# A change to a kernel

A Trainium2 kernel in raw Bass. Each change is traced through the code before it is run; then its result is given, and at the end why.

## The inputs

From the reference program:

~~~python
kernel_name = 'mk_flamingo_gated_d4_seqx_r4_73cd3e'
~~~

The reference program's inputs, by name, type and shape:

~~~text
x: float32 [16, 128, 256]
ctx_1024: float32 [16, 128, 256]
mask_BxSxS2_ik1: int32 [16, 128, 128]
g_xattn: float32 [4]
g_ffn: float32 [4]
L0_ffn_norm1_w: float32 [256]
L0_ffn_Wq: float32 [256, 256]
L0_ffn_Wk: float32 [256, 64]
L0_ffn_Wv: float32 [256, 64]
L0_ffn_Wo: float32 [256, 256]
L0_ffn_norm2_w: float32 [256]
L0_ffn_router_w: float32 [256, 8]
L0_ffn_router_b: float32 [8]
L0_ffn_W1: float32 [8, 256, 1024]
L0_ffn_b1: float32 [8, 1024]
L0_ffn_W2: float32 [8, 256, 1024]
L0_ffn_b2: float32 [8, 1024]
L0_ffn_W3: float32 [8, 1024, 256]
L0_ffn_b3: float32 [8, 256]
L1_xattn_Wq: float32 [256, 256]
L1_xattn_bq: float32 [256]
L1_xattn_Wk: float32 [256, 256]
L1_xattn_bk: float32 [256]
L1_xattn_Wv: float32 [256, 256]
L1_xattn_bv: float32 [256]
L1_xattn_Wo: float32 [256, 256]
L1_xattn_bo: float32 [256]
L1_ffn_sg_w: float32 [512, 256]
L1_ffn_su_w: float32 [512, 256]
L1_ffn_sd_w: float32 [256, 512]
L1_ffn_router_w: float32 [8, 256]
L1_ffn_routing_bias: float32 [8]
L1_ffn_wg: float32 [8, 512, 256]
L1_ffn_wu: float32 [8, 512, 256]
L1_ffn_wd: float32 [8, 256, 512]
L2_xattn_w_sim: float32 [768]
L2_xattn_b_sim: float32 [1]
L2_xattn_W_qv: float32 [1024, 256]
L2_xattn_b_qv: float32 [256]
L2_ffn_clip_x: float32 [1]
L2_ffn_clip_down: float32 [1]
L2_ffn_w_gate: float32 [704, 256]
L2_ffn_w_up: float32 [704, 256]
L2_ffn_w_down: float32 [256, 704]
L3_xattn_gamma: float32 [256]
L3_xattn_beta: float32 [256]
L3_ffn_Wg: float32 [4, 256]
L3_ffn_bg: float32 [4]
L3_ffn_Wi: float32 [1024, 256]
L3_ffn_Wo: float32 [256, 1024]
L3_ffn_A: float32 [4, 4, 256]
L3_ffn_B: float32 [4, 1024, 4]
~~~

## The kernel

This version passes the check below. Parts that the changes do not touch are left out, as marked.

~~~python
from contextlib import ExitStack
import numpy as np
import concourse.bass as bass
from concourse import mybir
ALU = mybir.AluOpType
ACT = mybir.ActivationFunctionType
AX = mybir.AxisListType.X
F32 = mybir.dt.float32
BF16 = mybir.dt.bfloat16
F32R = mybir.dt.float32r
I32 = mybir.dt.int32
U32 = mybir.dt.uint32
B, S, D = 16, 128, 256
# ... lines 14 to 55 left out
def build(nc, I, out):
# ... lines 57 to 71 left out
    with top:
# ... lines 73 to 81 left out
        PS = top.enter_context(nc.psum_tensor("PS", [P, NB, BANK], F32))
# ... lines 83 to 379 left out
        def attention_core(tag, QT, KT, V, AO, groups, causal):
            with ExitStack() as c:
                ER, PR, KR = 4, 2, 3
                KBD = sb_in(c, f"{tag}_KBD", [P, KR, 4, P])
                E = sb_in(c, f"{tag}_E", [P, ER, 2 * BANK])
                PT = sb_in(c, f"{tag}_PT", [P, PR, 2 * BANK])
                NM = sb_in(c, f"{tag}_NM", [P, ER, 8])
                RD = sb_in(c, f"{tag}_RD", [P, 2, NH])
                CM = sb_in(c, f"{tag}_CM", [P, 4, P], BF16)
                OS = sb_in(c, f"{tag}_OS", [P, BANK])
                names_ = ("cm", "kbd", "s", "max", "shifted", "exp", "turned", "pt", "pv", "rd", "ao", "clear", "os", "rows")
                (s_cm, s_kbd, s_s, s_max, s_shift, s_exp, s_turn, s_pt, s_pv, s_rd, s_ao, s_clear, s_os, s_row) = (
                    sem(f"{tag}_{n}") for n in names_)
                bank = lambda h, half: PS[:, 2 * (h % 2) + half, :]
                both = lambda h: PS[:, 2 * (h % 2):2 * (h % 2) + 2, :].rearrange("p u (g s) -> p (u g) s", s=P)
                TP = PS[:, 4:6, :].rearrange("p u n -> p (u n)")
                OT = PS[:, 6, :]
                O = PS[:, 7, :].rearrange("p (h e) -> p h e", e=32)
                STEPS = 2 * B
                with nc.Block() as block:
                    @block.gpsimd
                    def _(pool):
                        for h in range(STEPS):
                            b, chunk = h // 2, h % 2
                            if h >= KR:
                                pool.wait_ge(s_s, h - KR + 1)
                            nc.gpsimd.tensor_tensor(
                                KBD[:, h % KR, :, :],
                                KT[:, chunk, b * S:(b + 1) * S].rearrange("p (o s) -> p o s", o=1)
                                .broadcast_to([P, 4, S]),
                                CONST[:, C_HEAD:C_HEAD + 4].rearrange("p (h o) -> p h o", o=1)
                                .broadcast_to([P, 4, S]),
                                ALU.mult).then_inc(s_kbd, 1)
                    @block.tensor
                    def _(pe):
                        if causal:
                            pe.wait_ge(s_cm, 1)
                        def scores(h):
                            b, chunk = h // 2, h % 2
                            pe.wait_ge(s_kbd, h + 1)
                            if h >= 2:
                                pe.wait_ge(s_shift, h - 1)
                            if causal:
                                for half in range(2):
                                    nc.tensor.matmul(bank(h, half), IDB[:, :], CM[:, :, :], start=True, stop=False)
                            for half in range(2):
                                rows = slice(64 * half, 64 * half + 64)
                                ins = nc.tensor.matmul(bank(h, half), QT[rows, chunk, b * S:(b + 1) * S],
                                                       KBD[rows, h % KR, :, :], start=not causal, stop=True)
                            ins.then_inc(s_s, 1)
                        def turn(h):
                            pe.wait_ge(s_exp, h + 1)
                            if h >= 1:
                                pe.wait_ge(s_pt, h)
                            for n in range(8):
                                ins = nc.tensor.transpose(TP[:, n * P:(n + 1) * P],
                                                          E[:, h % ER, n * P:(n + 1) * P], IDENT)
                            ins.then_inc(s_turn, 1)
                        def values(h):
                            b, chunk = h // 2, h % 2
                            pe.wait_ge(s_pt, h + 1)
                            if h == 0:
                                pe.wait_ge(s_clear, 1)
                            if chunk == 0 and b >= 1:
                                pe.wait_ge(s_os, b)
                            for n in range(8):
                                head, slot, at = 8 * chunk + n, 2 * chunk + n // 4, 32 * (n % 4)
                                ins = nc.tensor.matmul(OT[at:at + DH + 1, slot * P:(slot + 1) * P],
                                                       V[:, b, head * groups // NH, :],
                                                       PT[:, h % PR, n * P:(n + 1) * P],
                                                       start=True, stop=True, skip_group_check=True)
                            ins.then_inc(s_pv, 1)
                        def turn_rows(b):
                            pe.wait_ge(s_os, b + 1)
                            if b >= 1:
                                pe.wait_ge(s_ao, b)
                            for slot in range(4):
                                ins = nc.tensor.transpose(PS[:, 7, slot * P:(slot + 1) * P],
                                                          OS[:, slot * P:(slot + 1) * P], IDENT)
                            ins.then_inc(s_row, 1)
# ... lines 460 to 471 stand in the diff
                        if causal:
                            nc.vector.tensor_copy(
                                CM[:, :, :], CONST[:, C_CAUSAL:C_CAUSAL + P].rearrange("p (o s) -> p o s", o=1)
                                .broadcast_to([P, 4, P])).then_inc(s_cm, 1)
                        def largest(h):
                            dve.wait_ge(s_s, h + 1)
                            nc.vector.tensor_reduce(NM[:, h % ER, :], both(h), AX, ALU.max, negate=True).then_inc(s_max, 1)
                        def shift(h):
                            dve.wait_ge(s_max, h + 1)
                            if h >= ER:
                                dve.wait_ge(s_turn, h - ER + 1)
                            nc.vector.tensor_tensor(
                                E[:, h % ER, :].rearrange("p (g s) -> p g s", s=P), both(h),
                                NM[:, h % ER, :].rearrange("p (g o) -> p g o", o=1).broadcast_to([P, 8, P]),
                                ALU.add).then_inc(s_shift, 1)
                        def sums(b):
                            dve.wait_ge(s_row, b + 1)
                            nc.vector.reciprocal(RD[:, b % 2, :], O[:, :, DH]).then_inc(s_rd, 1)
                        def norm(b):
                            dve.wait_ge(s_rd, b + 1)
                            nc.vector.tensor_tensor(
                                AO[:, b, :].rearrange("p (h e) -> p h e", e=DH), O[:, :, 0:DH],
                                RD[:, b % 2, :].rearrange("p (h o) -> p h o", o=1).broadcast_to([P, NH, DH]),
                                ALU.mult).then_inc(s_ao, 1)
                        for h in range(STEPS):
                            largest(h)
                            if h % 2 == 0 and h >= 6:
                                sums((h - 6) // 2)
                            shift(h)
                            if h % 2 == 0 and h >= 6:
                                norm((h - 6) // 2)
                        for b in range((STEPS - 8) // 2 + 1, B):
                            sums(b)
                            norm(b)
                    @block.scalar
                    def _(act):
                        def copy(h):
                            act.wait_ge(s_turn, h + 1)
                            if h >= PR:
                                act.wait_ge(s_pv, h - PR + 1)
                            nc.scalar.copy(PT[:, h % PR, :], TP).then_inc(s_pt, 1)
                        def columns(b):
                            act.wait_ge(s_pv, 2 * b + 2)
# ... lines 515 to 525 stand in the diff
                                                     scale=DH ** -0.5).then_inc(s_exp, 1)
        def l0_attention():
            layernorm("l0a_ln", rms=True, have_stats=True)
            with ExitStack() as c:
                new_zt(c)
                AO = sb_in(c, "l0a_AO", [P, B, D])
                with ExitStack() as c2:
                    V = sb_in(c2, "l0a_V", [P, B, NG, DH + 1])
                    QT = sb_in(c2, "l0a_QT", [P, KD, T])
                    KT = sb_in(c2, "l0a_KT", [P, KD, T])
                    with ExitStack() as c3:
                        W = sb_in(c3, "l0a_W", [P, KD, 2 * D + NG * DH])
                        XR = AO
                        with ExitStack() as c4:
                            ZS = sb_in(c4, "l0a_ZS", [P, B, D])
                            TMP = sb_in(c4, "l0a_TMP", [P, 2, B, P])
                            N1 = sb_in(c4, "l0a_N1", [P, D])
                            CS = sb_in(c4, "l0a_CS", [P, 4, P])
                            s_w, s_n, s_cs, s_zs, s_za, s_p, s_q, s_xr, s_tr, s_td, s_ta = (
                                sem(f"l0a_{n}") for n in ("w", "norm_w", "tables", "zs_dve", "zs_act", "prod",
                                                          "prod_pool", "xr", "xr_turned", "zt_dve", "zt_act"))
                            with nc.Block() as block:
                                @block.sync
                                def _(sp):
                                    sp.dma_start(N1[:, :], I["norm1_rows"]).then_inc(s_n, 16)
                                    at = 0
                                    for w, n in (("L0_ffn_Wq", D), ("wk_rep", D), ("L0_ffn_Wv", NG * DH)):
                                        sp.dma_start(W[:, :, at:at + n],
                                                     I[w].rearrange("(k p) n -> p k n", p=P)).then_inc(s_w, 16)
                                        at += n
                                    sp.wait_ge(s_w, 48)
                                    sp.wait_ge(s_ctxT, 16)
                                HB = B // 2
                                half = lambda h: slice(h * HB, (h + 1) * HB)
                                parity = lambda h, par: (ZS[:, half(h), :]
                                                         .rearrange("p b (i two) -> p b two i", two=2)[:, :, par, :])
                                table = lambda n: (CS[:, n, :].rearrange("p (o i) -> p o i", o=1)
                                                   .broadcast_to([P, HB, P]))
                                @block.vector
                                def _(dve):
                                    dve.wait_ge(s_n, 16)
                                    we = N1[:, :].rearrange("p (i two) -> p two i", two=2)
                                    for n, (tab, par) in enumerate(((C_COS, 0), (C_SIN, 1), (C_SIN, 0), (C_COS, 1))):
                                        nc.vector.tensor_tensor(CS[:, n, :], CONST[:, tab:tab + P], we[:, par, :],
                                                                ALU.mult).then_inc(s_cs, 1)
                                    for b in range(0, B, 2):
                                        nc.vector.tensor_scalar(ZS[:, b, :], Z[:, b, :], SMALL[:, 3, b:b + 1], None,
                                                                ALU.mult).then_inc(s_zs, 1)
                                    dve.wait_ge(s_cs, 4)
                                    def products(h):
                                        dve.wait_ge(s_za, (h + 1) * HB // 2)
                                        dve.wait_ge(s_zs, (h + 1) * HB // 2)
                                        for out, par, n in ((XR[:, half(h), 0:P], 0, 0), (XR[:, half(h), P:D], 0, 2),
                                                            (TMP[:, 1, half(h), :], 1, 3)):
                                            nc.vector.tensor_tensor(out, parity(h, par), table(n), ALU.mult).then_inc(s_p, 1)
                                    def sums(h):
                                        dve.wait_ge(s_p, 3 * (h + 1))
                                        nc.vector.tensor_tensor(XR[:, half(h), P:D], XR[:, half(h), P:D],
                                                                TMP[:, 1, half(h), :], ALU.add).then_inc(s_xr, 1)
                                        dve.wait_ge(s_q, h + 1)
                                        nc.vector.tensor_tensor(XR[:, half(h), 0:P], XR[:, half(h), 0:P],
                                                                TMP[:, 0, half(h), :], ALU.subtract).then_inc(s_xr, 1)
                                    products(0)
                                    products(1)
                                    sums(0)
                                    sums(1)
                                    for i in range(6, B // 2):
                                        dve.wait_ge(s_tr, i + 1)
                                        nc.vector.tensor_copy(pair_target(ZT, i), pair_bank(i, F32)).then_inc(s_td, 1)
                                @block.scalar
                                def _(act):
                                    for b in range(1, B, 2):
                                        nc.scalar.mul(ZS[:, b, :], Z[:, b, :], SMALL[:, 3, b:b + 1]).then_inc(s_za, 1)
                                    for i in range(6):
                                        act.wait_ge(s_tr, i + 1)
                                        nc.scalar.copy(pair_target(ZT, i), pair_bank(i, F32)).then_inc(s_ta, 1)
                                @block.gpsimd
                                def _(pool):
                                    pool.wait_ge(s_cs, 4)
                                    for h in range(2):
# ... lines 606 to 707 left out
        def l1_queries(QT, WO, BO):
            GR, GB = 4, 4
            with ExitStack() as c:
# ... lines 711 to 720 left out
                with nc.Block() as block:
# ... lines 722 to 771 left out
                    def _(act):
# ... lines 773 to 781 left out
                        def columns(g):
                            for i in (2 * g, 2 * g + 1):
                                act.wait_ge(s_tr, i + 1)
                                nc.scalar.copy(pair_target(ZT, i), pair_bank(i % 4, F32)).then_inc(s_zt, 1)
# ... lines 786 to 791 left out
                        for g in range(GR):
# ... lines 793 to 796 left out
                            columns(g)
# ... lines 798 to 1152 left out
        def expert_tiles(tag, weights, TAB, fill=None, place=None):
# ... lines 1154 to 1163 left out
            with ExitStack() as c:
# ... lines 1165 to 1209 left out
                with nc.Block(no_gpsimd_drain=True) as block:
# ... lines 1211 to 1235 left out
                    def _(pe):
                        def turn(i, j):
                            pe.wait_ge(s_row[j % 2], 16 * R * (i + j // 2 + 1))
                            if begun(i, j, 2):
                                pe.wait_ge(s_cl, 2 * i + j - 1)
                            for k in range(KD):
                                for r in range(R):
                                    ins = nc.tensor.transpose(tb(j)[:, (k * R + r) * P:(k * R + r + 1) * P],
                                                              ROW[:, j % 2, r, k * P:(k + 1) * P], IDENT)
                            ins.then_inc(s_turn, 1)
# ... lines 1246 to 1278 left out
                        def tile(i, j):
                            for f in range(NF):
# ... lines 1281 to 1283 left out
                                if f == NF // 2 and exists(i, j + 1):
                                    turn(i, j + 1)
# ... lines 1286 to 1288 left out
                        turn(0, 0)
# ... lines 1290 to 1814 left out
        def l2_attention():
            HEAD = 4
            LAG = 10
            GROUP = 4
            with ExitStack() as c:
# ... lines 1820 to 1852 left out
                STEPS = B + LAG + 1
# ... lines 1854 to 1856 left out
                with nc.Block() as block:
# ... lines 1858 to 1864 left out
                    def _(pe):
# ... lines 1866 to 1872 left out
                        def turn(b):
                            normalised(pe, b)
                            if b >= 2:
                                pe.wait_ge(s_zt, b - 1)
                            for k in range(KD):
                                ins = nc.tensor.transpose(zbank(b)[:, k, :], Z[:, b, k * P:(k + 1) * P], IDENT)
                            ins.then_inc(s_tr, 1)
# ... lines 1880 to 1944 left out
                        for t in range(STEPS):
                            if t < B:
                                turn(t)
# ... lines 1948 to 1989 left out
                    def _(act):
# ... lines 1991 to 2028 left out
                        for t in range(STEPS):
# ... lines 2030 to 2046 left out
                    def _(dve):
# ... lines 2048 to 2051 left out
                        def columns(b):
                            dve.wait_ge(s_tr, b + 1)
                            nc.vector.tensor_copy(ZT[:, :, tok(b)], zbank(b)).then_inc(s_zt, 1)
# ... lines 2055 to 2099 left out
                        for t in range(STEPS):
                            if t % 2 == 0 and t + 2 < B:
                                normalise(t + 2)
                            if t < B:
                                columns(t)
# ... lines 2105 to 2362 left out
        def l3_attention():
            HEAD, PARTS = 4, 4
            PB = B // PARTS
            with ExitStack() as c:
# ... lines 2367 to 2386 left out
                STEPS = B + 6
                def both(eng, b, even, odd):
                    eng.wait_ge(odd if b % 2 else even, b // 2 + 1)
                with nc.Block() as block:
# ... lines 2391 to 2397 left out
                    def _(pe):
                        def turn(b):
                            both(pe, b, s_zd, s_za)
                            if b >= 2:
                                both(pe, b - 2, s_ztd, s_zta)
                            for k in range(KD):
                                ins = nc.tensor.transpose(zbank(b)[:, k, :], Z[:, b, k * P:(k + 1) * P], IDENT)
                            ins.then_inc(s_tr, 1)
# ... lines 2406 to 2425 left out
                        for t in range(STEPS):
                            if t < B:
                                turn(t)
# ... lines 2429 to 2435 left out
                    def _(act):
# ... lines 2437 to 2443 left out
                        def columns(b):
                            act.wait_ge(s_tr, b + 1)
                            nc.scalar.copy(ZT[:, :, tok(b)], zbank(b)).then_inc(s_zta, 1)
# ... lines 2447 to 2457 left out
                        for t in range(STEPS):
                            if t % 2 and t + 2 < B:
                                normalise(t + 2)
                            if t % 2 and t < B:
                                columns(t)
# ... lines 2463 to 2482 left out
                    def _(dve):
# ... lines 2484 to 2492 left out
                        def columns(b):
                            dve.wait_ge(s_tr, b + 1)
                            nc.vector.tensor_copy(ZT[:, :, tok(b)], zbank(b)).then_inc(s_ztd, 1)
# ... lines 2496 to 2521 left out
                        for t in range(STEPS):
                            if t % 2 == 0 and t + 2 < B:
                                normalise(t + 2)
                            if t % 2 == 0 and t < B:
                                columns(t)
# ... lines 2527 to 2545 left out
        def l3_ffn():
# ... lines 2547 to 2553 left out
            with ExitStack() as c:
# ... lines 2555 to 2604 left out
                with nc.Block() as block:
# ... lines 2606 to 2618 left out
                    def _(pe):
                        def turn(i):
                            pe.wait_ge(s_zd, i + 1)
                            pe.wait_ge(s_za, i + 1)
                            if i >= 2:
                                pe.wait_ge(s_zta if i % 2 else s_ztd, i // 2)
                            for k in range(KD):
                                for j in range(2):
                                    ins = nc.tensor.transpose(turn_bank(i)[:, k, j, :],
                                                              Z[:, 2 * i + j, k * P:(k + 1) * P], IDENT)
                            ins.then_inc(s_tr, 1)
# ... lines 2630 to 2692 left out
                        turn(0)
                        turn(1)
                        logits(0, 0, FIRST)
                        for i in range(2, pairs):
                            turn(i)
# ... lines 2698 to 2717 left out
                    def _(act):
# ... lines 2719 to 2725 left out
                        def columns(i):
                            act.wait_ge(s_tr, i + 1)
                            nc.scalar.copy(pair_target(ZT, i), turn_bank(i)).then_inc(s_zta, 1)
# ... lines 2729 to 2759 left out
                        columns(1)
# ... lines 2761 to 2764 left out
                        columns(3)
                        exponential(0)
                        cols_high(0)
                        columns(5)
                        columns(7)
# ... lines 2770 to 2819 left out
                    def _(dve):
# ... lines 2821 to 2825 left out
                        def columns(i):
                            dve.wait_ge(s_tr, i + 1)
                            nc.vector.tensor_copy(pair_target(ZT, i), turn_bank(i)).then_inc(s_ztd, 1)
# ... lines 2829 to 2921 left out
                        columns(0)
# ... lines 2923 to 2927 left out
                        columns(2)
                        softmax(0)
                        columns(4)
                        order(0)
                        columns(6)
# ... lines 2933 to 3044 left out
~~~

## The check

Each version is built for the chip and then run in the instruction-level simulator with its race detector on. The run must end, and the outputs must be finite and agree with the reference within bounds. A version can fail by a data race, a semaphore race, a deadlock, NaN or inf, wrong values, a read of memory that it has not written, or a refusal by the build. The simulator fills memory that was never written with NaN and refuses most reads of bytes that still belong to an earlier tile. The race detector takes semaphore waits and drains, with what follows from them, as order. Queue order serves between TensorE's matmuls and transposes, except in the row-tile case below; on another engine it does not order a compute instruction's write after an earlier compute instruction's read, whatever the distance. It also counts as data races, when nothing orders them, two engines on one PSUM bank and 32-partition quadrant, reads included; two matmuls from different row tiles of one tiling mode into one bank and quadrant; and two Pool instructions in which different Q7 cores both read or both write the same 16 partitions, the cores being counted from each operand's start partition. A wait on an engine's compute instruction covers its earlier compute instructions. Most reads of SBUF or PSUM bytes last written under another tensor's name are refused, padding included.

## Change 1, to the kernel above

~~~diff
--- before.py
+++ after.py
@@ -460,12 +460,12 @@
                         for h in range(STEPS + 5):
                             if h < STEPS:
                                 scores(h)
-                            if h >= 5 and h % 2 == 1:
-                                turn_rows((h - 5) // 2)
-                            if 2 <= h < STEPS + 2:
-                                turn(h - 2)
+                            if h >= 6 and h % 2 == 0:
+                                turn_rows((h - 6) // 2)
                             if 3 <= h < STEPS + 3:
-                                values(h - 3)
+                                turn(h - 3)
+                            if 4 <= h < STEPS + 4:
+                                values(h - 4)
                     @block.vector
                     def _(dve):
                         nc.vector.memset(OT, 0.0).then_inc(s_clear, 1)
@@ -515,11 +515,11 @@
                             if b >= 1:
                                 act.wait_ge(s_row, b)
                             nc.scalar.copy(OS[:, :], OT).then_inc(s_os, 1)
-                        for h in range(STEPS + 5):
-                            if h >= 5 and h % 2 == 1:
-                                columns((h - 5) // 2)
+                        for h in range(STEPS + 4):
                             if 2 <= h < STEPS + 2:
                                 copy(h - 2)
+                            if h >= 4 and h % 2 == 0:
+                                columns((h - 4) // 2)
                             if h < STEPS:
                                 act.wait_ge(s_shift, h + 1)
                                 nc.scalar.activation(E[:, h % ER, :], E[:, h % ER, :], ACT.Exp,
~~~

### Trace

1. The diff, hunk by hunk.
 - PE loop, `range(STEPS + 5)`, unchanged length: `turn_rows` moves from odd `h` (h = 2b+5) to even `h` (h = 2b+6), `turn` goes from `h - 2` to `h - 3`, and `values` from `h - 3` to `h - 4`. It touches E, PT, OS, TP (banks 4 and 5), OT (bank 6), bank 7, and s_exp, s_pt, s_turn, s_pv, s_os, s_ao, s_row.
 - ACT loop: the range falls to `STEPS + 4`. `columns` moves from before `copy` at h = 2b+5 to after `copy` at h = 2b+4. It touches TP, PT, OT, OS, and s_turn, s_pv, s_row, s_os, s_pt.

2. Trip counts, with STEPS = 32.
 - PE h = 0..36. Scores run 0..31. `turn_rows((h - 6) // 2)` fires at h = 6, 8, .., 36, giving b = 0..15.
 - `turn(h - 3)` for 3 <= h < 35 gives 0..31, and `values(h - 4)` for 4 <= h < 36 gives 0..31.
 - ACT h = 0..35. `copy(h - 2)` gives 0..31, and `columns` at h = 4, .., 34 gives b = 0..15. Exp gives 0..31.
 - DVE is untouched: sums and norm 0..12 at h = 6..30, then the tail `range(13, 16)`.
 Every semaphore reaches the value its last wait asks for: s_turn 32, s_pv 32, s_os 16, s_row 16.

3. Does the start deadlock?
 - PE 0..2 runs scores(0..2); scores(2) waits s_shift >= 1. DVE supplies shift(0) and shift(1) after s_s. ACT 0 and 1 run exp(0) and exp(1). ACT 2 blocks in copy(0) on s_turn >= 1.
 - PE 3: scores(3) waits s_shift >= 2, given by shift(1), which needs no ACT work. Then turn(0) waits s_exp >= 1, already met. copy(0) is released, and ACT 2 ends with exp(2).
 - PE 4: scores(4) waits shift(2). turn(1) waits s_exp >= 2 and s_pt >= 1, both met. values(0) waits s_pt >= 1 and s_clear.
 - ACT 3: copy(1) on s_turn >= 2, exp(3). ACT 4: copy(2) needs s_turn >= 3, which is turn(2) at PE 5. PE 5's scores(5) needs shift(3), and turn(2) needs s_exp >= 3 and s_pt >= 2, all from ACT 2 and 3 or DVE 3.
 - PE 5 then runs values(1) on s_pt >= 2. ACT 4's columns(0) waits s_pv >= 2 and passes.
 No cycle in the opening.

4. The new order places `columns` in front of exp(4). Can the PE need exp(4) before values(1)? Exp(4) is first awaited by turn(4) at PE 7, while values(1) is at PE 5. In general columns(b) at ACT 2b+4 needs values(2b+1) at PE 2b+5, and everything in PE 2b+5 asks of ACT at most copy(2b+1) and exp(2b+2), from ACT trips 2b+3 and 2b+2. The wait `act.wait_ge(s_row, b)` needs turn_rows(b-1) at PE 2b+4, which is earlier still.

5. DVE against the PE at even trips. DVE h = 6: largest(6) needs scores(6), first in PE 6. sums(0) waits s_row >= 1, given by turn_rows(0), second in PE 6, which waits s_os >= 1 from ACT 4. Scores(6) itself needs s_shift >= 5, so shift(4), done on DVE before trip 6. Nothing at PE 6 ahead of turn_rows(0) asks for shift(6), which stands behind sums(0). This holds for every b up to 12: sums(b) is at DVE 2b+6 and turn_rows(b) at PE 2b+6.

6. A middle trip, h = 20.
 - PE 20: scores(20) waits s_shift >= 19. turn_rows(7) waits s_os >= 8 (columns(7), ACT 18, needing values(15) at PE 19) and s_ao >= 7 (norm(6), DVE 18, whose shift(18) needs s_turn >= 15, turn(14) at PE 17). turn(17) waits s_exp >= 18 and s_pt >= 17 (copy(16), ACT 18). values(16) waits s_pt >= 17 and s_os >= 8.
 - ACT 20: copy(18) waits s_turn >= 19 (PE 21) and s_pv >= 17 (values(16), PE 20). columns(8) waits s_pv >= 18 (PE 21) and s_row >= 8 (PE 20). Exp(20) waits shift(20).
 - Is PE 21 reachable? scores(21) needs s_shift >= 20, shift(19), which needs turn(15). It is.

7. The drain. PE 32: turn_rows(13) waits s_os >= 14 (ACT 30) and s_ao >= 13 (norm(12), DVE 30). PE 34: turn_rows(14) needs norm(13) in the DVE tail, which needs only turn_rows(13). PE 34 also runs turn(31); PE 35 runs values(31) on s_pt >= 32. columns(15) at ACT 34 gets s_pv >= 32. PE 36 gets s_os >= 16 and s_ao >= 15. The tail finishes with norm(15).

8. E has four slots and turn now lags three. Can shift(h) overwrite E[h % 4] while turn(h-4) reads it? `dve.wait_ge(s_turn, h - ER + 1)` is turn(h-4)'s completion. For h = 20 it is turn(16) at PE 19, and scores(22), the first to need shift(20), comes three trips later. Safe and live. That turn waited exp(h-4), so the exp write is ordered as well.

9. PT has two slots and values lags one turn behind. Copy(k) overwrites slot k % 2, last read by values(k-2). `act.wait_ge(s_pv, h - PR + 1)` with k gives s_pv >= k-1, exactly that. First case: copy(2) waits s_pv >= 1, values(0) at PE 4, ahead of PE 5's turn(2).

10. TP: turn(k) waits s_pt >= k, so copy(k-1) has finished reading banks 4 and 5. copy(k) waits s_turn >= k+1. No two engines meet there.

11. OT, bank 6: columns(b) reads the whole bank with all four quadrants. values(2b) and values(2b+1) finished by s_pv >= 2b+2. The next TensorE write is values(2b+2) at PE 2b+6, chunk 0, which waits s_os >= b+1. Since copy(2b+2) now comes before columns(b), values(2b+2)'s s_pt wait does not show that columns(b) has read OT; the separate `pe.wait_ge(s_os, b)` does, as does turn_rows(b)'s own s_os wait, earlier in the same PE trip. The memset is ordered by s_clear before values(0), and so before the first columns.

12. OS, one slot: columns(b) overwrites what turn_rows(b-1) reads, and s_row >= b orders it. turn_rows(b) reads after s_os >= b+1. s_os cannot run ahead to b+2, since columns(b+1) waits s_row >= b+1.

13. Bank 7 and RD: turn_rows(b) waits s_ao >= b, so norm(b-1) and the earlier sums read are over. sums(b) follows s_row. RD[b % 2] was read by norm(b-2), complete through that same s_ao chain.

14. Scores, KBD, NM: their waits on s_s, s_shift, s_kbd are untouched, and no ACT or turn wait guarded them. largest(h) overwrites NM[h % 4] after scores(h), which waited shift(h-2), so shift(h-4)'s read is done.

15. Semaphores: each of s_turn, s_pt, s_pv, s_os, s_row, s_exp is incremented on one engine, by the instruction itself. The Trainium skill's PSUM page says such an update fires on completion. Operands and engines are those of the old code.

16. Weighing. No cycle, no unordered pair and no count mismatch was found. The riskiest access is columns(b) reading OT after copy(2b+2) has already released PT for values(2b+2); `pe.wait_ge(s_os, b)` in `values` closes it. The forecast is that the change is a consistent rescheduling and passes.

Verdict before the run: it passes the check (chance of passing: 96 in 100).

### Result

The version passed the check. It also gave the right result on a Trainium2 chip.

## Why change 1 passed

A near version failed with a data race:

~~~text
PsumBankConflict: PSUM bank conflict (core 0): DVE READ(PS) and the earlier PE WRITE(PS) both use PSUM bank 7, partitions 0-31, and nothing orders them: the earlier instruction is PE instruction #812 and engine DVE is only synchronized with PE instructions through #808.
Prior Instruction I-1677 :  PE Matmult out=[dt.float32@PS_set+3968:[[4096, 128], [1, 128]]] in=[dt.float32@CONST_set:[[792, 128], [1, 128]], dt.float32@l0a_OS_set+384:[[512, 128], [1, 128]]] start_tensor_calc=True stop_tensor_calc=True is_transpose=True tile_size=(128, 128) tile_position=(0, 0)  update:S[l0a_rows]++1
[cut]
~~~

From that version to this one:

~~~diff
--- before.py
+++ after.py
@@ -467,5 +467,4 @@
                             if 4 <= h < STEPS + 4:
                                 values(h - 4)
-                        turn_rows(B - 1)
                     @block.vector
                     def _(dve):
~~~

Moving `turn_rows` to even trips risks losing the last batch or turning it twice. In `for h in range(STEPS + 5)` the last trip is h = 36, and `turn_rows((h - 6) // 2)` there gives b = 15. Each of 0 to 15 is issued once. Bank 7 is safe because `pe.wait_ge(s_ao, b)` holds each turn until norm(b-1) has read it, and `dve.wait_ge(s_row, b + 1)` holds sums(b) until the turn completes.

The near version added `turn_rows(B - 1)` after the loop. Its waits, s_os >= 16 and s_ao >= 15, were already met by the loop's own turn_rows(15). Nothing made it wait for norm(15), which alone raises s_ao to 16. The message fits: PE #812 is the last of four transposes (offset 3968 is bank 7, slot 3), carries `l0a_rows`, and DVE is synchronized only through #808, likely the loop's turn_rows(15). The DVE read is likely sums(15) or norm(15), which the printed text does not name. The pairing comes from the code; the rule that two engines may not meet unordered on one bank and quadrant comes from the check, the message and the Trainium skill's PSUM page.

The other moved work is held too: `pe.wait_ge(s_os, b)` protects bank 6, and the s_pv and s_row waits on ACT protect PT and OS.

The trace in hindsight. The forecast was right. Step 2 decides it by counting turn_rows for b = 0..15 with no repeat, and step 13 gives the bank 7 order; steps 3 to 7 close the deadlock question.

Step 7 is false in saying norm(13) "needs only turn_rows(13)": on the DVE queue it also follows the loop's shift(31), which waits s_turn >= 28, that is turn(27) at PE 30. That is still earlier than PE 34.

Step 11 is false in "copy(2b+2) now comes before columns(b)" as a novelty: the old loop already ran that copy at trip 2b+4 and columns(b) at 2b+5. What is new is columns(b) ahead of exp(2b+4).

The result settles the doubts about liveness and about banks 6 and 7 under the check. No deciding step rested on left-out lines.

To carry over. When a pipelined loop's lag changes, recount the last trip of every shifted call together with any call after the loop. A repeated call can find its waits already met and write a PSUM bank that another engine is still reading.
